# A change to a kernel

A Trainium2 kernel in raw Bass. Each change is traced through the code before it is run; then its result is given, and at the end why.

## The inputs

The reference program's inputs, by name, type and shape:

~~~text
x: float32 [3125, 256]
src: int32 [100000]
dst: int32 [100000]
edge_attr_32: float32 [100000, 32]
edge_type_3: int32 [100000]
L0_gnn_W_layer: float32 [256, 256]
L0_gnn_b_layer: float32 [256]
L0_gnn_w_a1: float32 [1, 256]
L0_gnn_b_a1: float32 [1]
L0_gnn_w_a2: float32 [1, 256]
L0_gnn_b_a2: float32 [1]
L0_ffn_attention_mask: float32 [8, 1, 1, 256]
L0_ffn_wr: float32 [256, 1]
L0_ffn_br: float32 [1]
L0_ffn_w1: float32 [256, 1024]
L0_ffn_b1: float32 [1024]
L0_ffn_w2: float32 [1024, 256]
L0_ffn_b2: float32 [256]
L1_gnn_weights: float32 [3, 3, 256, 256]
L1_gnn_roots: float32 [3, 256, 256]
L1_gnn_biases: float32 [3, 256]
L1_gnn_edge_w: float32 [32, 256]
L1_gnn_edge_b: float32 [256]
L1_ffn_Wr: float32 [256, 8]
L1_ffn_br: float32 [8]
L1_ffn_W1: float32 [8, 256, 512]
L1_ffn_b1: float32 [8, 512]
L1_ffn_W2: float32 [8, 512, 256]
L1_ffn_b2: float32 [8, 256]
L1_ffn_gamma: float32 [256]
L1_ffn_beta: float32 [256]
~~~

## The kernel

This version passes the check below. Parts that the changes do not touch are left out, as marked.

~~~python
import math
from contextlib import ExitStack
import concourse.bass as bass
from concourse import mybir
FP32 = mybir.dt.float32
BF16 = mybir.dt.bfloat16
FP16 = mybir.dt.float16
INT32 = mybir.dt.int32
ALU = mybir.AluOpType
ACT = mybir.ActivationFunctionType
X_AXIS = mybir.AxisListType.X
ds = bass.ds
P = 128
N = 3125
D = 256
# ... lines 16 to 19 left out
EP, EC = 125, 800
R = 3
F_ATTR = 32
# ... lines 23 to 25 left out
NE, FE = 8, 512
HID = 1024
BKT_A, BKT_B = NT, R * NT
def slots_tiles(buckets):
    return -(-((E + buckets * (P - 1)) // P) // 8) * 8
TA, TB = slots_tiles(BKT_A), slots_tiles(BKT_B)
QB = TB // 4
TURN = 8
# ... lines 34 to 43 stand in the diff
    ctx = ExitStack()
    with ctx:
        def sb(name, shape, dt=FP32):
            return ctx.enter_context(nc.sbuf_tensor(name, shape, dt))[:]
        sems = {}
        def S(name):
            if name not in sems:
                sems[name] = ctx.enter_context(nc.semaphore(name))
            return sems[name]
# ... lines 53 to 58 left out
        def landed_before(l, h):
            return (64 * turns_G(h) if h < 5 else 0) + l * 64 * ((TB // 4 - h + XG - 1) // XG)
        def fed_before(l, h):
            staged = 2 * 16 * (EC // 80) if h >= 4 else 0
            return staged + (0 if l is None else (16 * turns_A(h) if h < 4 else 0) + l * 16 * turns(h))
        def dram(name, shape, dt=FP32):
            return nc.dram_tensor(name, shape, dt, kind="Internal").ap()
        def due(value):
            return not isinstance(value, int) or value > 0
        class Steps:
            def __init__(self, eng, name):
                self.eng, self.name, self.n = eng, name, 0
            def did(self, ins):
                ins.then_inc(S(self.name), 1)
                self.n += 1
            def settle(self):
                self.eng.wait_ge(S(self.name), self.n)
            def run(self, ins):
                self.did(ins)
                self.settle()
        def looped(eng, n, body):
            body(0)
            with eng.Fori(1, n - 1) as i:
                body(i)
            body(n - 1)
        x_mem = sb("x_mem", [P, NT * D])
        x_sb = x_mem.rearrange("p (t d) -> p t d", d=D)
        xnt_mem = sb("xnt_mem", [P, NT * D + NT * HC])
# ... lines 87 to 89 left out
        acc_mem = sb("acc_mem", [P, (BKT_B + 1) * AC])
        acc = acc_mem.rearrange("p (w c) -> p w c", c=AC)
        sort_mem = sb("sort_mem", [P, 7 * EC])
        keyA, keyB = (sort_mem[:EP, k * EC // 2:(k + 1) * EC // 2].bitcast(BF16) for k in range(2))
        dstm, segp = (sort_mem[:EP, (1 + k) * EC:(2 + k) * EC] for k in range(2))
# ... lines 95 to 101 stand in the diff
            v = z_mem[:, lo:lo + n]
            return v if dt == FP32 else v.bitcast(dt)
        iota = sb("iota", [P, P])
        iota_col = sb("iota_col", [P, 1])
        iota_b = sb("iota_b", [P, P], BF16)
        ident = sb("ident", [P, P])
        ident_b = sb("ident_b", [P, P], BF16)
# ... lines 109 to 113 left out
        small = sb("small", [P, 512])
# ... lines 115 to 127 left out
        winge = acc_mem[:, o:o + TB]; o += TB
# ... lines 129 to 134 left out
        lone = acc_mem[:EP, o:o + 2 * 256].bitcast(FP16).rearrange("p (h k s) -> p h k s", h=2, k=4); o += 2 * 256
        lput = acc_mem[:EP, o:o + 2 * 512].bitcast(FP16).rearrange("p (h k v s) -> p h k v s", h=2, k=4, v=2); o += 2 * 512
        acc_end = (BKT_B + 1) * AC
        assert o <= acc_end, o
# ... lines 139 to 153 stand in the diff
        tone = xn_mem[:EP, o:o + 8 * TA // 2].bitcast(FP16).rearrange("p (h k t) -> p h k t", h=2, k=4)
# ... lines 155 to 198 left out
        real = small[:, 457:458]
        b1_sb = small[:, 460:468]
        br_sb = small[:, 468:469]
        low = z(0, P)
# ... lines 203 to 216 stand in the diff
        flat = sort_mem[:, 8 * D:16 * D].rearrange("p (h m d) -> p h m d", h=2, m=4)
        inv = small[:, 320:395]
        biased = z(5000, D)
        gate = small[:, 0:64]
# ... lines 221 to 232 left out
        BODIES = EC // 20
# ... lines 234 to 240 left out
        def _(sp):
# ... lines 242 to 262 left out
            def keep(i, quads=10):
                for j in range(quads):
                    h, turn = j % 5, 2 * i + j // 5
# ... lines 266 to 270 left out
            sp.wait_ge(S("addr_ready"), BODIES)
            for u in range(2):
                sp.wait_ge(S(f"edges_stored{u}"), BODIES // 2 * 16)
            def stage_edges(n):
                for u in range(4):
                    if due(n * 320):
                        sp.wait_ge(S(f"edges_put{u}"), n * 320)
                        sp.sem_inc(S("passed"), 1)
                    i = 4 * n + u
                    sp.dma_start(stB[:EP, u, :, :].rearrange("p c w -> p (c w)"),
# ... lines 281 to 289 stand in the diff
            for l in range(LAYERS):
# ... lines 291 to 297 left out
            recs = recB_d.rearrange("(p t) w -> p (t w)", p=P)
            for l in range(LAYERS):
# ... lines 300 to 305 left out
                        .then_inc(S("state_stored"), 16)
# ... lines 307 to 327 stand in the diff
            sp.dma_start(x_sb, x2_d.rearrange("(t p) d -> p t d", p=P)).then_inc(S("x2_moved"), 16)
# ... lines 329 to 356 left out
        def _(pool):
# ... lines 358 to 378 left out
            def gather_h(i, quads=10):
                for j in range(quads):
                    h, turn, Q = j % 5, 2 * i + j // 5, 10 * i + j
                    if due(turn * 16):
                        pool.wait_ge(S(f"kept{h}"), turn * 16)
# ... lines 384 to 386 left out
                    pool.sem_inc(S("passed_pool"), 1)
                    for k in range(4):
                        pool.indirect_dma_start(
                            out=pay[:, h, k, :], out_offset=None, in_=h_d,
# ... lines 391 to 397 stand in the diff
                for u in range(4):
                    pool.wait_ge(S(f"fed{4 + u}"), n * 32 + 32)
                    pool.sem_inc(S("passed_pool"), 1)
# ... lines 401 to 404 left out
            pool.wait_ge(S("filled"), 16 * (-(-(TB // 8) // 27)))
            looped(pool, BODIES // 4, scatter_edges)
            for l in range(LAYERS):
# ... lines 408 to 417 left out
                def gather_x(i, quads=TURN):
                    for h in range(quads):
# ... lines 420 to 424 left out
                        for k in range(4):
                            pool.indirect_dma_start(
                                out=xg[h % XG][:, k, :], out_offset=None, in_=x_d,
                                in_offset=bass.IndirectOffsetOnAxis(ap=reci[h][:, k, W_SRC:W_SRC + 1], axis=0))\
                                .then_inc(S(f"landed{h % XG}"), 16)
# ... lines 430 to 432 left out
        def _(act):
            a = nc.scalar
            attr = t["edge_attr_32"].rearrange("(p e) f -> p (e f)", e=EC)
            def sqrt_of_var(n):
                if due(n):
                    act.wait_ge(S("var_ready"), n)
# ... lines 439 to 445 stand in the diff
                nb = s["nb"]
                act.wait_ge(S("base_ready"), s["n"] + 1)
                for k in range(3):
                    act.dma_start(s["base_d"][k, :].rearrange("(k j b) -> j k b", j=100, b=nb),
                                  base_p[k][:100, :8 * nb].rearrange("j (k b) -> j k b", b=nb)).then_inc(S("base_stored"), 16)
                act.wait_ge(S("base_stored"), s["n"] * 48 + 48)
            def load_rows(i, h):
                if due(4 * i + 2 * h - 2):
# ... lines 454 to 473 stand in the diff
            store_base(SORT_B)
# ... lines 475 to 477 left out
            def put_values(Q, h):
# ... lines 479 to 481 left out
                for k in range(4):
                    c = ds(4 * Q + k, 1)
                    a.activation(lput[:, h, k, 0, :], lone[:, h, k, :], ACT.Copy, scale=dstm[:, c]).then_inc(S("values_put"), 1)
# ... lines 485 to 489 left out
            def stage_quad(Q, h, turn):
                if due(Q - 4):
                    act.wait_ge(S("v_ready"), Q - 4)
                if due(turn * 64):
                    act.wait_ge(S(f"landed{h}"), turn * 64)
                act.sem_inc(S("passed"), 1)
                a.activation(gidx[:, h, :], recA[:, ds(Q * 4, 4), 0], ACT.Copy).then_inc(S("act_stepG"), 1)
                a.activation(gseg[:, h, :], recA[:, ds(Q * 4, 4), 1], ACT.Copy).then_inc(S("act_stepG"), 1)
                act.wait_ge(S("act_stepG"), Q * 2 + 2)
                act.sem_inc(S("passed"), 1)
                act.sem_inc(S("gidx_staged"), 1)
            def gather_side(n):
                for u in range(2):
# ... lines 503 to 512 stand in the diff
                        for h in range(2):
# ... lines 514 to 530 stand in the diff
                act.wait_ge(S("oneh_turned"), Q + 1)
                if due(Q - 1):
                    act.wait_ge(S("am_ready"), Q - 1)
                a.activation(onet[:, h, :, :].rearrange("p k s -> p (k s)"), bank[h], ACT.Copy)\
                    .then_inc(S("onet_ready"), 1)
            def weigh(Q, h, n):
# ... lines 537 to 539 left out
                act.wait_ge(S(f"fed{h}"), fed_before(None, h) + n * 16 + 16)
# ... lines 541 to 597 left out
            for u in range(2):
                act.wait_ge(S(f"edges_stored{u}"), BODIES // 2 * 16)
# ... lines 600 to 604 left out
            act.dma_start(w_row, tok_d.broadcast_to([P, NP_])).then_inc(S("router_row"), 16)
            act.wait_ge(S("mod_w_loaded"), 48)
            hidden(0, ACT.Gelu_apprx_tanh)
            sqrt_of_var(3)
# ... lines 609 to 628 stand in the diff
                act.wait_ge(S("flushed_b"), l * TB + TB)
                a_flat = lambda tt, h: [
                    a.activation(flat[:, h, r, :], acc_mem[:, ds((tt + r * NT) * AC, D)], ACT.Copy,
                                 scale=inv[:, ds(tt + r * NT, 1)]) for r in range(R)
                ] + [a.activation(flat[:, h, 3, :], xn_mem[:, ds(tt * D, D)], ACT.Copy)]
                def flatten(tt, h):
                    if due(2 * tt - 2):
                        act.wait_ge(S("flat_turned"), l * 2 * NT + 2 * tt - 2)
                    act.sem_inc(S("passed"), 1)
# ... lines 638 to 654 left out
        def _(pe):
            m = nc.tensor
            pe.wait_ge(S("const_ready"), 1)
            def count(s):
                nb, cols, n_ = s["nb"], s["cols"], s["n"]
# ... lines 660 to 672 left out
                for half in range(2):
                    pe.wait_ge(S("rows_copied"), n_ * 2 + half + 1)
                    G = s["bodies"] * 2
                    for c in range(cols):
                        last = m.transpose(bank[2 + half][:nb, c * G:(c + 1) * G], prod[half][:G, c * nb:(c + 1) * nb],
# ... lines 678 to 682 left out
                for k in range(8):
                    last = m.transpose(bank[3][:100, k * nb:(k + 1) * nb] if k * nb + nb <= 512 else
# ... lines 685 to 818 left out
            def turn_all(n, ready):
                for tt in range(NT):
# ... lines 821 to 823 left out
                    for k in range(2):
                        last = m.transpose(bank[tt % 2][:, k * P:(k + 1) * P], xn[:, tt, k * P:(k + 1) * P], ident)
                    last.then_inc(S("xn_all"), 1)
            def two_products(n):
                def up(c, m_):
                    for j in range(8):
                        if due(c * 8 + j - 3):
                            pe.wait_ge(S("hid_ready"), n * 56 + c * 8 + j - 3)
                        for k in range(2):
                            last = m.matmul(bank[j % 4][:, :m_], w1_sb[:, k, j * P:(j + 1) * P], xt[:, k, ds(c * 512, m_)],
                                            start=(k == 0), stop=(k == 1))
                        last.then_inc(S("up_done"), 1)
                def down(c, h, m_):
                    pe.wait_ge(S("hid_ready"), n * 56 + c * 8 + 8)
                    for q in range(m_ // P):
                        if due(c * 4 + q - 3):
                            pe.wait_ge(S("tok_added"), n * NT + c * 4 + q - 3)
                        for j in range(8):
                            last = m.matmul(bank[4 + q][:, :D], hid_sb[:, h, j, q * P:(q + 1) * P], w2_sb[:, j, :],
# ... lines 843 to 858 left out
            m.transpose(bank[7][:NT, :P], tok_w, ident).then_inc(S("router_pe"), 1)
# ... lines 860 to 862 left out
            for l in range(LAYERS):
                if l == 0:
                    pe.wait_ge(S("edge_w_ready"), 1)
# ... lines 866 to 909 stand in the diff
                    pe.wait_ge(S("flat_ready"), l * NT + tt + 1)
                    if due(2 * tt - 2):
                        pe.wait_ge(S("turn_copied"), l * 2 * NT + 2 * tt - 2)
                    for b in range(2):
                        for r in range(4):
                            last = m.transpose(bank[2 * h + b][:, r * P:(r + 1) * P],
                                               flat[:, h, 2 * b + r // 2, (r % 2) * P:(r % 2 + 1) * P], ident)
                        last.then_inc(S("flat_turned"), 1)
                def apply(tt, h):
# ... lines 919 to 921 left out
                    o_ = bank[4 + h][:, :D]
                    for r in range(8):
                        last = m.matmul(o_, turned[:, h, r * P:(r + 1) * P], lw[:, l, r, :], start=(r == 0), stop=(r == 7))
# ... lines 925 to 939 left out
            for k in range(2):
                last = m.matmul(bank[6][0:1, 0:NE], small[:, 490 + k:491 + k], wr_sb[:, k, :], start=(k == 0), stop=(k == 1))
# ... lines 942 to 948 left out
        def _(dve):
# ... lines 950 to 973 left out
            def count(s):
# ... lines 975 to 990 left out
                G = s["bodies"] * 2
# ... lines 992 to 1027 left out
                st.run(v.tensor_tensor(base_p[2][:100, full], base_r[:100, full], base_p[1][:100, full], ALU.subtract))
                dve.sem_inc(S("base_ready"), 1)
                dve.wait_ge(S("win_summed"), n_ + 1)
# ... lines 1031 to 1038 stand in the diff
                    dve.wait_ge(S("ranked"), q + 1)
                    v.tensor_tensor(prod[k % 2][:, :10 * BKT_A], bank[k % 2][:EP, :10 * BKT_A],
                                    hot(SORT_A, k, q)[:EP], ALU.mult).then_inc(S("rank_masked"), 1)
# ... lines 1042 to 1046 left out
                v.tensor_scalar(slotf[:, ds(i * 40, 40)], slotg[:, :40], 0.0, None, ALU.add).then_inc(S("slots_kept"), 1)
# ... lines 1048 to 1054 left out
            def late_onehots(i):
                for k in range(4):
                    kr = hot_late(k)[:EP].rearrange("p (c b) -> p c b", b=BKT_B)
# ... lines 1058 to 1068 stand in the diff
                v.tensor_tensor(prodL[k % 2][:, :5 * BKT_B], bank[2 + k % 2][:EP, :5 * BKT_B],
                                hot_late(k)[:EP], ALU.mult).then_inc(S("rank_masked"), 1)
                dve.wait_ge(S("rank_masked"), GROUPS_A + q + 1)
# ... lines 1072 to 1081 stand in the diff
                v.tensor_copy(slot_i, slotgL).then_inc(S("slots_kept"), 1)
                dve.wait_ge(S("slots_kept"), kept + i * 3 + 1)
                v.tensor_single_scalar(row_i, slot_i, 127, ALU.bitwise_and).then_inc(S("slots_kept"), 1)
                v.tensor_single_scalar(slot_i, slot_i, 7, ALU.logical_shift_right).then_inc(S("slots_kept"), 1)
# ... lines 1086 to 1148 left out
            dve.sem_inc(S("htab_ready"), 1)
# ... lines 1150 to 1187 left out
                    dve.sem_inc(S("passed"), 1)
                v.tensor_reduce(vmax[:, ds(Q * 4, 4)], bank[h].rearrange("p (k e) -> p k e", k=4), X_AXIS, ALU.max)\
                    .then_inc(S("v_maxed"), 1)
            def select(Q, h, g_, turn):
# ... lines 1192 to 1195 left out
                for k in range(4):
                    last = v.tensor_scalar(vsel[:, h, k, :], iota, gseg[:, g_, k:k + 1], pay[:, g_, k, HC - 1:HC],
                                           ALU.is_equal, ALU.mult)
                last.then_inc(S("v_ready"), 1)
                v.tensor_scalar(recA[:, ds(Q * 4, 4), 0], pay[:, g_, :, HC - 1], 0.0, None, ALU.add).then_inc(S("a2_kept"), 1)
                if not (isinstance(Q, int) and Q == 0):
                    maxima(Q - 1, 1 - h)
            def gather_side(n):
# ... lines 1204 to 1210 stand in the diff
                    late_group(i, 1)
# ... lines 1212 to 1218 stand in the diff
            looped(dve, BODIES // 2, gather_side)
            select(5 * BODIES, 0, 0, BODIES)
            select(5 * BODIES + 1, 1, 1, BODIES)
# ... lines 1222 to 1228 left out
            for c, src in enumerate((ta1, tm)):
                st.run(v.tensor_copy(tbl[:, :, c, 0], src))
                st.run(v.tensor_tensor(src, src, tbl[:, :, c, 0], ALU.subtract))
# ... lines 1232 to 1248 stand in the diff
                v.tensor_tensor(seg1[:, h, :, :], iota.rearrange("p (a s) -> p a s", a=1).broadcast_to([P, 4, P]),
                                recA[:, ds(Q * 4, 4), 1:2].broadcast_to([P, 4, P]), ALU.is_equal)\
# ... lines 1251 to 1255 left out
            def logit_sum(Q, h):
                am = amv[:, h, 0:8].rearrange("p (k c) -> p k c", c=2)
                dve.wait_ge(S("am_read"), Q + 1)
                v.tensor_tensor(amv[:, h, 8:12], am[:, :, 0], recA[:, ds(Q * 4, 4), 0], ALU.add).then_inc(S("lin_step"), 1)
# ... lines 1260 to 1263 left out
            def logit_less(Q, h):
                am = amv[:, h, 0:8].rearrange("p (k c) -> p k c", c=2)
                dve.wait_ge(S("lin_step"), Q * 2 + 2)
                v.tensor_tensor(amv[:, h, 12:16], amv[:, h, 8:12], am[:, :, 1], ALU.subtract).then_inc(S("logit_ready"), 1)
# ... lines 1268 to 1272 left out
            def attend(i, quads=4):
                for h in range(quads):
                    Q = 4 * i + h
# ... lines 1276 to 1283 stand in the diff
                        onehot(Q + 3, (h + 3) % 4)
# ... lines 1285 to 1307 stand in the diff
            st.run(v.reciprocal(rs, rs))
            for tt in range(NT):
                st.did(v.scalar_tensor_tensor(x_sb[:, tt, :], acc[:, tt, :D], rs[:, tt:tt + 1], x_sb[:, tt, :],
                                              ALU.mult, ALU.add))
            st.settle()
            dve.sem_inc(S("x1_ready"), 1)
# ... lines 1314 to 1336 left out
            for tt in range(NT):
# ... lines 1338 to 1349 left out
                st.run(v.scalar_tensor_tensor(y, y, cf, xn[:, tt, :], ALU.mult, ALU.add))
                st.run(v.tensor_tensor(x_sb[:, tt, :], x_sb[:, tt, :], y, ALU.add))
# ... lines 1352 to 1371 stand in the diff
            for l in range(LAYERS):
                if l:
                    dve.wait_ge(S("flat_ready"), (l - 1) * NT + NT)
# ... lines 1375 to 1416 stand in the diff
                    st.run(v.reciprocal(inv, inv))
                dve.sem_inc(S("inv_ready"), 1)
# ... lines 1419 to 1472 left out
            G = lambda a_, b_: gate[0:1, a_:b_]
# ... lines 1474 to 1553 left out
~~~

## The check

Each version is built for the chip and then run in the instruction-level simulator with its race detector on. The run must end, and the outputs must be finite and agree with the reference within bounds. A version can fail by a data race, a semaphore race, a deadlock, NaN or inf, wrong values, a read of memory that it has not written, or a refusal by the build. The simulator fills memory that was never written with NaN and refuses most reads of bytes that still belong to an earlier tile.

## Change 1, to the kernel above

~~~diff
--- before.py
+++ after.py
@@ -34,10 +34,9 @@
 XG = 8
 assert TB // 4 % TURN == 6
 assert TA // 4 == EC // 4 + 2
-W_SRC, W_SEG = 50, 51
-RW = 52
+W_SRC, W_SEG = 32, 33
+RW = 34
 MID = N // 2
-KA = 3 * F_ATTR + 3
 HC = D + 2
 AC = D + 1
 def build(nc, t, out):
@@ -95,7 +94,7 @@
         itemB = sort_mem[:EP, 3 * EC:5 * EC].rearrange("p (c e) -> p c e", c=2)
         tileA = sort_mem[:EP, 5 * EC:6 * EC]
         addrB = sort_mem[:, 6 * EC:7 * EC].bitcast(INT32)
-        winpA, winpB = sb("winpA", [1, TA // 2], INT32), sb("winpB", [1, TB // 2], INT32)
+        winpA, winpB = sb("winpA", [1, TA // 4], INT32), sb("winpB", [1, TB // 4], INT32)
         z_mem = sb("z_mem", [P, 5500])
         def z(lo, n, dt=FP32):
             assert lo + n <= 5500
@@ -139,15 +138,16 @@
         held = xnt_mem[:, 0:BKT_A * EC // 2].bitcast(BF16)
         o = NT * D
         attr_in = xnt_mem[:EP, o:o + 2 * 640].rearrange("p (h c f) -> p h c f", h=2, f=F_ATTR); o += 2 * 640
-        attr_r = xnt_mem[:EP, o:o + 640].rearrange("p (c f) -> p c f", f=F_ATTR); o += 640
         erec_mem = xnt_mem[:EP, o:o + 40 * RW]; o += 40 * RW
-        erec, erecb = (m_.rearrange("p (h c w) -> p h c w", h=2, c=20) for m_ in (erec_mem, erec_mem.bitcast(BF16)))
+        erec = erec_mem.rearrange("p (h c w) -> p h c w", h=2, c=20)
         kringL = xnt_mem[:, o:o + 4 * 192].bitcast(BF16).rearrange("p (k c) -> p k c", k=4); o += 4 * 192
         prodL = [xnt_mem[:EP, o + k * 384:o + (k + 1) * 384] for k in range(2)]; o += 2 * 384
         slotgL = xnt_mem[:EP, o:o + 20]; o += 20
         slot_i, row_i = (xnt_mem[:EP, o + k * 20:o + (k + 1) * 20].bitcast(INT32) for k in range(2)); o += 40
         assert o <= NT * D + NT * HC
-        bank = [ctx.enter_context(nc.psum_tensor(f"bank{k}", [P, 512], FP32))[:] for k in range(8)]
+        banks = ctx.enter_context(nc.psum_tensor("banks", [P, 8 * 512], FP32))[:]
+        bank = [banks[:, 512 * k:512 * (k + 1)] for k in range(8)]
+        proj = banks[:, 0:2048].rearrange("p (k n) -> p k n", k=4)
         o = 0
         recA = xn_mem[:, o:o + 2 * TA].rearrange("p (t c) -> p t c", c=2); o += 2 * TA
         winA = xn_mem[:, o:o + TA]; o += TA
@@ -203,14 +203,20 @@
         w_turn = z(P, P)
         lw = xt_mem[:, 0:LAYERS * 8 * D].rearrange("p (l m d) -> p l m d", l=LAYERS, m=8)
         rec_mem = [x_mem[:, 16 * D + k * 4 * RW:16 * D + (k + 1) * 4 * RW] for k in range(TURN)]
-        rec, recb, reci = ([(m_ if dt == FP32 else m_.bitcast(dt)).rearrange("p (k w) -> p k w", k=4) for m_ in rec_mem]
-                           for dt in (FP32, BF16, INT32))
-        at = z(512, 512, BF16).rearrange("p (h n) -> p h n", h=2)
+        rec, reci = ([(m_ if dt == FP32 else m_.bitcast(dt)).rearrange("p (k w) -> p k w", k=4) for m_ in rec_mem]
+                     for dt in (FP32, INT32))
+        at = z(512, 256).rearrange("p (h n) -> p h n", h=2)
         oneh = z(1024, 1024).rearrange("p (h k s) -> p h k s", h=2, k=4)
         msg = z(2048, 8 * AC).rearrange("p (h k c) -> p h k c", h=2, k=4)
-        we = z(4104, 3 * 128, BF16).rearrange("p (m d) -> p m d", m=3)
-        we_f = z(4488, D)
-        we_r = z(4744, D)
+        we = z(4240, D)
+        wb = z(4496, 128, BF16)
+        one16 = z(4624, 64, BF16)
+        be_f = z(4688, D)
+        be_r = z(768, D)
+        attc = z(768, 256).rearrange("p (h n) -> p h n", h=2)
+        be_p = [z(256 + 128 * k, 128, BF16) for k in range(2)]
+        winB = sort_mem[0:1, 16 * D:16 * D + TB].bitcast(INT32)
+        winB4 = winB.rearrange("p (a b) -> p a b", b=4)
         xg = [m_[:, k * 4 * D:(k + 1) * 4 * D].rearrange("p (k d) -> p k d", k=4)
               for m_ in (sort_mem, x_mem) for k in range(4)]
         turned = sort_mem[:, 0:8 * D].rearrange("p (h n) -> p h n", h=2)
@@ -281,9 +287,9 @@
                                  edge_d[:, ds(i * 20 * RW, 20 * RW)]).then_inc(S(f"fed{4 + u}"), 16)
                     sp.dma_start(stB_i[:EP, u, :], addrB[:EP, ds(i * 20, 20)]).then_inc(S(f"fed{4 + u}"), 16)
             looped(sp, BODIES // 4, stage_edges)
-            for k in range(3):
-                sp.dma_start(we_f[32 * k:32 * k + 32, :], t["L1_gnn_edge_w"]).then_inc(S("edge_w_loaded"), 16)
-            sp.dma_start(we_f[96:99, :], t["L1_gnn_edge_b"].rearrange("(a d) -> a d", a=1).broadcast_to([3, D]))\
+            for k in range(4):
+                sp.dma_start(we[32 * k:32 * k + 32, :], t["L1_gnn_edge_w"]).then_inc(S("edge_w_loaded"), 16)
+            sp.dma_start(be_f, t["L1_gnn_edge_b"].rearrange("(a d) -> a d", a=1).broadcast_to([P, D]))\
                 .then_inc(S("edge_w_loaded"), 16)
             sp.wait_ge(S("x2_ready"), 1)
             sp.dma_start(x2_d.rearrange("(t p) d -> p t d", p=P), x_sb).then_inc(S("x2_moved"), 16)
@@ -307,21 +313,14 @@
                 if l == 0:
                     sp.wait_ge(S("edge_w_ready"), 1)
                     sp.wait_ge(S("x2_moved"), 16)
-                def feed(i, quads=TURN):
-                    for h in range(quads):
-                        Q = TURN * i + h
-                        if due(i):
-                            sp.wait_ge(S("rec_turned"), l * QB + Q - TURN + 1)
-                            sp.sem_inc(S("passed"), 1)
-                            sp.wait_ge(S(f"landed{h % XG}"), landed_before(l, h % XG) + (i * (TURN // XG) + h // XG) * 64
-                                       - (TURN // XG - 1) * 64)
-                            sp.sem_inc(S("passed"), 1)
-                            sp.wait_ge(S("seg_ready"), l * QB + Q - TURN + 1)
-                            sp.sem_inc(S("passed"), 1)
-                        sp.dma_start(rec[h].rearrange("p k w -> p (k w)"),
-                                     recs[:, ds(Q * 4 * RW, 4 * RW)]).then_inc(S(f"fed{h}"), 16)
-                looped(sp, TB // 4 // TURN, feed)
-                feed(TB // 4 // TURN, TB // 4 % TURN)
+                for Q in range(QB):
+                    h = Q % TURN
+                    if Q >= TURN:
+                        sp.wait_ge(S("attr_packed"), l * QB + Q - TURN + 1)
+                        sp.wait_ge(S(f"landed{h}"), landed_before(l, h) + Q // TURN * 64)
+                        sp.wait_ge(S("seg_ready"), l * QB + Q - TURN + 1)
+                    sp.dma_start(rec[h].rearrange("p k w -> p (k w)"),
+                                 recs[:, Q * 4 * RW:(Q + 1) * 4 * RW]).then_inc(S(f"fed{h}"), 16)
             sp.wait_ge(S("multiplied"), LAYERS * 2 * QB)
             sp.wait_ge(S("seg_ready"), LAYERS * QB)
             sp.wait_ge(S("rec_turned"), LAYERS * QB)
@@ -391,7 +390,6 @@
                             in_offset=bass.IndirectOffsetOnAxis(ap=gidx[:, h, k:k + 1], axis=0))\
                             .then_inc(S(f"landed{h}"), 16)
             pool.wait_ge(S("h_stored"), 16)
-            g.memset(erecb[:, :, :, 96:100], 1.0).then_inc(S("p_const"), 1)
             looped(pool, TA // 40, gather_h)
             gather_h(TA // 40, TA // 4 % 10)
             def scatter_edges(n):
@@ -439,7 +437,9 @@
                 a.activation(sd, sd, ACT.Sqrt).then_inc(S("std_ready"), 1)
             def load_attr(i, h):
                 if due(i - 1):
-                    act.wait_ge(S("attr_rest"), i - 1)
+                    act.wait_ge(S("attr_hi"), 3 * i - 3)
+                    if not isinstance(i, int):
+                        act.sem_inc(S("passed"), 1)
                 act.dma_start(attr_in[:, h, :, :].rearrange("p c f -> p (c f)"),
                               attr[:, ds(i * 640, 640)]).then_inc(S(f"attr_loaded{h}"), 16)
             def store_base(s):
@@ -454,20 +454,18 @@
                     act.wait_ge(S("ranked"), GROUPS_A + 4 * i + 2 * h - 2)
                 rows = baseB_d[:, ds((2 * i + h) * 10 * BKT_B, 10 * BKT_B)].rearrange("s (k c) -> s k c", k=2)
                 act.dma_start(kringL[EP:, 2 * h:2 * h + 2, :5 * BKT_B], rows).then_inc(S(f"row{h}"), 16)
-            def split_attr(i, h, n):
+            def make_records(i, h, n):
                 act.wait_ge(S(f"attr_loaded{h}"), n * 16 + 16)
                 if due(n):
                     act.wait_ge(S(f"edges_stored{h}"), n * 16)
-                a.activation(erecb[:, h, :, 0:32], attr_in[:, h, :, :], ACT.Copy).then_inc(S("attr_hi"), 1)
+                a.activation(erec[:, h, :, 0:F_ATTR], attr_in[:, h, :, :], ACT.Copy).then_inc(S("attr_hi"), 1)
                 a.activation(erec[:, h, :, W_SRC].bitcast(INT32), itemB[:, 0, ds(i * 20, 20)].bitcast(INT32), ACT.Copy)\
                     .then_inc(S("attr_hi"), 1)
                 a.activation(erec[:, h, :, W_SEG], itemB[:, 1, ds(i * 20, 20)], ACT.Copy).then_inc(S("attr_hi"), 1)
-            def split_middle(i, h):
-                act.wait_ge(S("attr_rest"), i + 1)
-                a.activation(erecb[:, h, :, 32:64], attr_r, ACT.Copy).then_inc(S("attr_mid"), 1)
             def store_edges(i, h):
-                act.wait_ge(S("attr_split"), i + 1)
                 act.wait_ge(S("attr_hi"), 3 * i + 3)
+                if not isinstance(i, int):
+                    act.sem_inc(S("passed"), 1)
                 act.dma_start(edge_d[:, ds(i * 20 * RW, 20 * RW)],
                               erec[:, h, :, :].rearrange("p c w -> p (c w)")).then_inc(S(f"edges_stored{h}"), 16)
             act.wait_ge(S("p_const"), 12)
@@ -503,10 +501,8 @@
                     i = 2 * n + u
                     first, last = isinstance(i, int) and i == 0, isinstance(i, int) and i == BODIES - 1
                     stage_quad(5 * i, 0, i)
-                    if not first:
-                        split_middle(i - 1, 1 - u)
-                        if not last:
-                            load_attr(i + 1, 1 - u)
+                    if not first and not last:
+                        load_attr(i + 1, 1 - u)
                     stage_quad(5 * i + 1, 1, i)
                     stage_quad(5 * i + 2, 2, i)
                     if not first:
@@ -514,17 +510,16 @@
                             load_rows(i, h)
                         store_edges(i - 1, 1 - u)
                     stage_quad(5 * i + 3, 3, i)
-                    split_attr(i, u, n)
+                    make_records(i, u, n)
                     stage_quad(5 * i + 4, 4, i)
             act.wait_ge(S("recA_made"), 4)
-            act.wait_ge(S("p_const"), 13)
+            act.wait_ge(S("h_stored"), 16)
             load_attr(0, 0)
             load_attr(1, 1)
             load_rows(0, 0)
             load_rows(0, 1)
             looped(act, BODIES // 2, gather_side)
             stage_quad(5 * BODIES, 0, BODIES)
-            split_middle(BODIES - 1, 1)
             stage_quad(5 * BODIES + 1, 1, BODIES)
             store_edges(BODIES - 1, 1)
             def turned_onehot(Q, h):
@@ -609,20 +604,29 @@
             for l in range(LAYERS):
                 def copy_attr(Q, h):
                     act.wait_ge(S("rec_turned"), l * QB + Q + 1)
-                    if due(2 * Q - 2):
-                        act.wait_ge(S("projected"), l * 2 * QB + 2 * Q - 2)
-                    a.activation(at[:KA, h, :], bank[h][:KA, 0:256].bitcast(BF16), ACT.Copy).then_inc(S("attr_ready"), 1)
+                    if due(Q - 1):
+                        act.wait_ge(S("projected"), l * QB + Q - 1)
+                    a.activation(at[:, h % 2, :], bank[4][:, h % 4 * P:(h % 4 + 1) * P], ACT.Copy).then_inc(S("attr_ready"), 1)
+                def pack_attr(Q, h, n):
+                    act.wait_ge(S(f"fed{h}"), fed_before(l, h) + n * 16 + 16)
+                    if due(Q - 1):
+                        act.wait_ge(S("rec_turned"), l * QB + Q - 1)
+                    a.activation(attc[:, h % 2, :].rearrange("p (k f) -> p k f", k=4), rec[h][:, :, 0:F_ATTR], ACT.Copy)                        .then_inc(S("attr_packed"), 1)
                 def relu_msg(i, quads=TURN):
                     for h in range(quads):
                         Q = TURN * i + h
-                        if quads == TURN or h + 2 < quads:
-                            copy_attr(Q + 2, h % 2)
                         for j in range(2):
                             act.wait_ge(S("multiplied"), l * 2 * QB + 2 * Q + j + 1)
                             mm = msg[:, h % 2, 2 * j:2 * j + 2, :D]
                             a.activation(mm, mm, ACT.Relu).then_inc(S("msg_ready"), 1)
-                copy_attr(0, 0)
-                copy_attr(1, 1)
+                        if quads == TURN or h + 2 < quads:
+                            copy_attr(Q + 2, h + 2)
+                        if quads == TURN or h + 3 < quads:
+                            pack_attr(Q + 3, (h + 3) % TURN, i + (h + 3) // TURN)
+                for q in range(3):
+                    pack_attr(q, q, 0)
+                    if q < 2:
+                        copy_attr(q, q)
                 looped(act, TB // 4 // TURN, relu_msg)
                 relu_msg(TB // 4 // TURN, TB // 4 % TURN)
                 act.wait_ge(S("inv_ready"), l + 1)
@@ -866,44 +870,41 @@
                     pe.wait_ge(S("tok_added"), NT)
                 else:
                     pe.wait_ge(S("updated"), (l - 1) * NT + NT)
-                def turn(Q, h, n):
-                    if due(Q - 1):
-                        pe.wait_ge(S("attr_ready"), l * QB + Q - 1)
-                    pe.wait_ge(S(f"fed{h}"), fed_before(l, h) + n * 16 + 16)
+                def turn(Q):
+                    if Q:
+                        pe.wait_ge(S("attr_ready"), l * QB + Q)
+                    pe.wait_ge(S("attr_packed"), l * QB + Q + 1)
+                    m.transpose(bank[4][:, Q % 4 * P:(Q % 4 + 1) * P], attc[:, Q % 2, :], ident).then_inc(S("rec_turned"), 1)
+                def project(Q):
+                    pe.wait_ge(S("attr_ready"), l * QB + Q + 1)
+                    if Q:
+                        pe.wait_ge(S("multiplied"), l * 2 * QB + 2 * Q)
                     for k in range(4):
-                        last = m.transpose(bank[h % 2][:KA, 0:256].bitcast(BF16)[:, k * P:(k + 1) * P],
-                                           recb[h][:, k, 0:KA], ident_b)
-                    last.then_inc(S("rec_turned"), 1)
-                def sums(Q, h):
+                        rows = slice(32 * k, 32 * k + 32)
+                        m.matmul(proj[:, k, :D], one16[rows, :], wb[rows, :], start=True, stop=False)
+                    for k in range(4):
+                        rows = slice(32 * k, 32 * k + 32)
+                        last = m.matmul(proj[:, k, :D], at[rows, Q % 2, :], we[rows, :], start=False, stop=True)
+                    last.then_inc(S("projected"), 1)
+                def sums(Q):
                     pe.wait_ge(S("seg_ready"), l * QB + Q + 1)
                     for k in range(4):
-                        pe.wait_ge(S("msg_ready"), l * 2 * QB + 2 * Q + k // 2 + 1)
-                        if due(Q * 4 + k - 3):
-                            pe.wait_ge(S("flushed_b"), l * TB + Q * 4 + k - 3)
-                        m.matmul(bank[4 + k][:, :AC], oneh[:, h, k, :], msg[:, h, k, :], start=True, stop=True)\
+                        tile = 4 * Q + k
+                        if k % 2 == 0:
+                            pe.wait_ge(S("msg_ready"), l * 2 * QB + 2 * Q + k // 2 + 1)
+                        if tile >= 3:
+                            pe.wait_ge(S("flushed_b"), l * TB + tile - 2)
+                        m.matmul(bank[5 + tile % 3][:, :AC], oneh[:, Q % 2, k, :], msg[:, Q % 2, k, :], start=True, stop=True)\
                             .then_inc(S("summed"), 1)
-                def edges(i, quads=TURN):
-                    for h in range(quads):
-                        Q = TURN * i + h
-                        pe.wait_ge(S("attr_ready"), l * QB + Q + 1)
-                        for j in range(2):
-                            if due(2 * Q + j - 1):
-                                pe.wait_ge(S("multiplied"), l * 2 * QB + 2 * Q + j - 1)
-                            for k in (2 * j, 2 * j + 1):
-                                o_ = bank[2 + j][:, (k % 2) * D:(k % 2 + 1) * D]
-                                m.matmul(o_, at[:KA, h % 2, k * P:(k + 1) * P], we[:KA, 0, :], start=True, stop=False)
-                                m.matmul(o_, at[:KA, h % 2, k * P:(k + 1) * P], we[:KA, 1, :], start=False, stop=False)
-                                last = m.matmul(o_, at[:KA, h % 2, k * P:(k + 1) * P], we[:KA, 2, :], start=False, stop=True)
-                            last.then_inc(S("projected"), 1)
-                        if quads == TURN or h + 2 < quads:
-                            turn(Q + 2, (h + 2) % TURN, i + (h + 2) // TURN)
-                        if not (isinstance(i, int) and Q == 0):
-                            sums(Q - 1, (h - 1) % 2)
-                turn(0, 0, 0)
-                turn(1, 1, 0)
-                looped(pe, TB // 4 // TURN, edges)
-                edges(TB // 4 // TURN, TB // 4 % TURN)
-                sums(TB // 4 - 1, 1)
+                turn(0)
+                turn(1)
+                for Q in range(QB):
+                    project(Q)
+                    if Q:
+                        sums(Q - 1)
+                    if Q + 2 < QB:
+                        turn(Q + 2)
+                sums(QB - 1)
                 pe.wait_ge(S("layer_w_loaded"), 16 * 13)
                 pe.wait_ge(S("flushed_b"), l * TB + TB)
                 def turn_flat(tt, h):
@@ -1031,8 +1032,12 @@
                 w = winbc
                 st.did(v.tensor_scalar(w[:, :512], bank[5][:, :], float(nb), None, ALU.min))
                 st.run(v.tensor_scalar(w[:, 512:T], bank[6][:, :T - 512], float(nb), None, ALU.min))
-                pair = w[0:1, :T].rearrange("p (a b) -> p a b", b=2)
-                st.run(v.scalar_tensor_tensor(s["winp"], pair[:, :, 1], nb + 1.0, pair[:, :, 0], ALU.mult, ALU.add))
+                four = w[0:1, :T].rearrange("p (a b) -> p a b", b=4)
+                upper = winge[0:1, :T // 4].bitcast(INT32)
+                st.did(v.scalar_tensor_tensor(s["winp"], four[:, :, 1], 128.0, four[:, :, 0], ALU.mult, ALU.add))
+                st.run(v.scalar_tensor_tensor(upper, four[:, :, 3], 128.0, four[:, :, 2], ALU.mult, ALU.add))
+                st.run(v.tensor_single_scalar(upper, upper, 14, ALU.logical_shift_left))
+                st.run(v.tensor_tensor(s["winp"], s["winp"], upper, ALU.bitwise_or))
             def rank_A(i):
                 for k in range(4):
                     q = i * 4 + k
@@ -1058,11 +1063,6 @@
                     io = iota_b[:EP, 0:BKT_B].rearrange("p (a b) -> p a b", a=1).broadcast_to([EP, 5, BKT_B])
                     ky = keyB[:, ds((i * 4 + k) * 5, 5)].rearrange("p (c a) -> p c a", a=1).broadcast_to([EP, 5, BKT_B])
                     v.tensor_tensor(kr, io, ky, ALU.is_equal).then_inc(S("onehot2"), 1)
-            def late_rest(i, h):
-                dve.wait_ge(S("attr_hi"), 3 * i + 1)
-                if due(i):
-                    dve.wait_ge(S("attr_split"), i)
-                v.tensor_tensor(attr_r, attr_in[:, h, :, :], erecb[:, h, :, 0:32], ALU.subtract).then_inc(S("attr_rest"), 1)
             def late_group(i, k):
                 q = i * 4 + k
                 dve.wait_ge(S("ranked"), GROUPS_A + q + 1)
@@ -1072,10 +1072,6 @@
                 v.tensor_reduce(slotgL[:, k * 5:(k + 1) * 5],
                                 prodL[k % 2][:, :5 * BKT_B].rearrange("p (c b) -> p c b", b=BKT_B),
                                 X_AXIS, ALU.add).then_inc(S("rank_summed"), 1)
-            def late_low(i, h):
-                dve.wait_ge(S("attr_mid"), i + 1)
-                v.tensor_tensor(erecb[:, h, :, 64:96], attr_r, erecb[:, h, :, 32:64], ALU.subtract)\
-                    .then_inc(S("attr_split"), 1)
             def late_address(i):
                 kept = SORT_A["bodies"]
                 dve.wait_ge(S("rank_summed"), GROUPS_A + i * 4 + 4)
@@ -1204,7 +1200,6 @@
                 for u in range(2):
                     i = 2 * n + u
                     select(5 * i, u, 0, i)
-                    late_rest(i, u)
                     late_onehots(i)
                     select(5 * i + 1, 1 - u, 1, i)
                     late_group(i, 0)
@@ -1212,7 +1207,6 @@
                     select(5 * i + 2, u, 2, i)
                     late_group(i, 2)
                     late_group(i, 3)
-                    late_low(i, u)
                     select(5 * i + 3, 1 - u, 3, i)
                     late_address(i)
                     select(5 * i + 4, u, 4, i)
@@ -1232,17 +1226,24 @@
                 st.run(v.tensor_copy(tbl[:, :, c, 1], src))
                 st.run(v.tensor_tensor(tbl[:, :, c, 2], src, tbl[:, :, c, 1], ALU.subtract))
             dve.sem_inc(S("tbl_ready"), 1)
-            def window_pair(Q, j, winp):
-                return dve.value_load(winp[0:1, ds(Q * 2 + j, 1)])
-            def flush(Q, k, pair, base, banks, summed, flushed, off):
-                w = pair % base if k % 2 == 0 else pair // base
+            def windows(Q, winp, base):
+                packed = dve.value_load(winp[0:1, ds(Q, 1)])
+                return [nc.s_assert_within((packed >> (7 * k)) & 127 if k else packed & 127, 0, base - 1,
+                                           skip_runtime_bounds_check_because="the windows are clamped to the spare one as they are packed") * AC
+                        for k in range(4)]
+            def offsets(Q):
+                return nc.values_load_multi_w_load_instructions(
+                    winB[0:1, 4 * Q:4 * Q + 4], [mybir.EngineType.DVE], min_val=0, max_val=BKT_B * AC,
+                    skip_runtime_bounds_check_because="the windows are clamped to the spare one as they are packed")[1]
+            def flush(Q, k, wins, bank_, summed, flushed, off):
                 if due(Q * 4 + k):
                     dve.wait_ge(flushed, off + Q * 4 + k)
-                dve.wait_ge(summed, off + Q * 4 + k + 1)
-                a_ = acc_mem[:, ds(w * AC, AC)]
-                v.tensor_tensor(a_, a_, bank[banks + k][:, :AC], ALU.add).then_inc(flushed, 1)
-            def flush_A(Q, k, pair):
-                flush(Q, k, pair, BKT_A + 1, 3, S("att_summed"), S("flushed"), 0)
+                if k % 2 == 0:
+                    dve.wait_ge(summed, off + Q * 4 + k + 2)
+                a_ = acc_mem[:, ds(wins[k], AC)]
+                v.tensor_tensor(a_, a_, bank_[:, :AC], ALU.add).then_inc(flushed, 1)
+            def flush_A(Q, k, wins):
+                flush(Q, k, wins, bank[3 + k], S("att_summed"), S("flushed"), 0)
             def onehot(Q, h):
                 if due(4 * Q - 12):
                     dve.wait_ge(S("att_summed"), 4 * Q - 12)
@@ -1276,8 +1277,8 @@
                     first = isinstance(i, int) and Q == 0
                     more = quads == 4 or h + 1 < quads
                     if not first:
-                        pair = window_pair(Q - 1, 0, winpA)
-                        flush_A(Q - 1, 0, pair)
+                        wins = windows(Q - 1, winpA, BKT_A + 1)
+                        flush_A(Q - 1, 0, wins)
                     if more:
                         logit_parts(Q + 1, (h + 1) % 2)
                     if quads == 4 and not (isinstance(i, int) and Q == TA // 16 * 4 - 1):
@@ -1285,23 +1286,22 @@
                     if more:
                         logit_sum(Q + 1, (h + 1) % 2)
                     if not first:
-                        flush_A(Q - 1, 1, pair)
+                        flush_A(Q - 1, 1, wins)
                     if more:
                         logit_leak(Q + 1, (h + 1) % 2)
-                    if not first:
-                        pair = window_pair(Q - 1, 1, winpA)
                     if more:
                         logit_less(Q + 1, (h + 1) % 2)
                     if not first:
-                        flush_A(Q - 1, 2, pair)
-                        flush_A(Q - 1, 3, pair)
+                        flush_A(Q - 1, 2, wins)
+                        flush_A(Q - 1, 3, wins)
             for q in range(3):
                 onehot(q, q)
             logit(0, 0)
             looped(dve, TA // 16, attend)
             attend(TA // 16, TA // 4 % 4)
+            wins = windows(TA // 4 - 1, winpA, BKT_A + 1)
             for k in range(4):
-                flush_A(TA // 4 - 1, k, window_pair(TA // 4 - 1, k // 2, winpA))
+                flush_A(TA // 4 - 1, k, wins)
             dve.wait_ge(S("flushed"), TA)
             st.run(v.tensor_scalar(rs, acc[:, 0:NT, D], 0.0, None, ALU.is_equal))
             st.run(v.tensor_tensor(rs, rs, acc[:, 0:NT, D], ALU.add))
@@ -1352,20 +1352,26 @@
                 norm_stats(x_sb, tt)
             st.settle()
             dve.sem_inc(S("x2_ready"), 1)
-            dve.wait_ge(S("edge_w_loaded"), 64)
-            st.run(v.tensor_copy(we[:KA, 0, :], we_f[:KA, :]))
-            st.run(v.tensor_tensor(we_r[:KA, :], we_f[:KA, :], we[:KA, 0, :], ALU.subtract))
-            st.run(v.tensor_copy(we[:KA, 1, :], we_r[:KA, :]))
-            st.run(v.tensor_tensor(we[:KA, 2, :], we_r[:KA, :], we[:KA, 1, :], ALU.subtract))
+            dve.wait_ge(S("edge_w_loaded"), 80)
+            st.did(v.memset(one16, 1.0))
+            st.run(v.tensor_copy(wb, be_f))
+            st.run(v.tensor_tensor(be_r, be_f, wb, ALU.subtract))
+            st.run(v.tensor_copy(be_p[0], be_r))
+            st.run(v.tensor_tensor(be_p[1], be_r, be_p[0], ALU.subtract))
+            row = small[:, 0:1].bitcast(INT32)
+            st.run(v.tensor_copy(row, iota_col))
+            st.run(v.tensor_single_scalar(row, row, 31, ALU.bitwise_and))
+            st.run(v.tensor_copy(small[:, 1:2], row))
+            for c in range(3):
+                st.run(v.tensor_scalar(small[:, 2 + c:3 + c], small[:, 1:2], float(c), None, ALU.is_equal))
+            st.run(v.tensor_scalar(wb, wb, small[:, 2:3], None, ALU.mult))
             for c in range(2):
-                msk = small[:, 0:1]
-                st.run(v.tensor_scalar(msk, iota_col, float(97 + c), None, ALU.is_equal))
-                st.run(v.tensor_scalar(we_r[:KA, :], we[:KA, 1 + c, :], msk[:KA], None, ALU.mult))
-                st.run(v.tensor_scalar(msk, iota_col, float(97 + c), None, ALU.not_equal))
-                st.run(v.scalar_tensor_tensor(we[:KA, 0, :], we[:KA, 0, :], msk[:KA], we_r[:KA, :], ALU.mult, ALU.add))
-            st.did(v.memset(we[96:KA, 1:3, :], 0.0))
+                st.run(v.scalar_tensor_tensor(wb, be_p[c], small[:, 3 + c:4 + c], wb, ALU.mult, ALU.add))
             st.did(v.memset(msg[:, :, :, D:AC], 1.0))
             dve.wait_ge(S("acc_zeroed"), 1)
+            for k in range(4):
+                st.run(v.tensor_scalar(winB4[:, :, k], winpB, 7 * k, 127, ALU.logical_shift_right, ALU.bitwise_and))
+            st.did(v.tensor_scalar(winB, winB, float(AC), None, ALU.mult))
             st.settle()
             dve.sem_inc(S("edge_w_ready"), 1)
             layer_norm(3, xn, "state_ready", stats_made=True, group=5)
@@ -1375,42 +1381,37 @@
                     st.did(v.memset(acc_mem[:, 38 * AC:], 0.0))
                     dve.wait_ge(S("acc_half"), l - 1 + 1)
                     st.settle()
-                def flush_B(Q, k, pair):
-                    flush(Q, k, pair, BKT_B + 1, 4, S("summed"), S("flushed_b"), l * TB)
-                def compare(Q, h, n):
-                    if due(4 * Q - 4):
-                        dve.wait_ge(S("summed"), l * TB + 4 * Q - 4)
-                    dve.wait_ge(S(f"fed{h}"), fed_before(l, h) + n * 16 + 16)
-                    v.tensor_tensor(oneh[:, h % 2, :, :], iota.rearrange("p (a s) -> p a s", a=1).broadcast_to([P, 4, P]),
+                def flush_B(Q, k, wins):
+                    flush(Q, k, wins, bank[5 + (4 * Q + k) % 3], S("summed"), S("flushed_b"), l * TB)
+                def compare(Q):
+                    h = Q % TURN
+                    dve.wait_ge(S(f"fed{h}"), fed_before(l, h) + Q // TURN * 16 + 16)
+                    v.tensor_tensor(oneh[:, Q % 2, :, :], iota.rearrange("p (a s) -> p a s", a=1).broadcast_to([P, 4, P]),
                                     rec[h][:, :, W_SEG:W_SEG + 1].broadcast_to([P, 4, P]), ALU.is_equal)\
                         .then_inc(S("seg_ready"), 1)
-                def multiply(Q, h, j, i):
-                    dve.wait_ge(S(f"landed{h % XG}"), landed_before(l, h % XG) + (i * (TURN // XG) + h // XG) * 64 + 64)
-                    dve.wait_ge(S("projected"), l * 2 * QB + 2 * Q + j + 1)
-                    if due(4 * Q - 4):
-                        dve.wait_ge(S("summed"), l * TB + 4 * Q - 4)
-                    v.tensor_tensor(msg[:, h % 2, 2 * j:2 * j + 2, :D], bank[2 + j].rearrange("p (k d) -> p k d", k=2),
-                                    xg[h % XG][:, 2 * j:2 * j + 2, :], ALU.mult).then_inc(S("multiplied"), 1)
-                def edges(i, quads=TURN):
-                    for h in range(quads):
-                        Q = TURN * i + h
-                        first = isinstance(i, int) and Q == 0
-                        multiply(Q, h, 0, i)
-                        if not first:
-                            pair = window_pair(Q - 1, 0, winpB)
-                            flush_B(Q - 1, 0, pair)
-                        multiply(Q, h, 1, i)
-                        if not first:
-                            flush_B(Q - 1, 1, pair)
-                        compare(Q, h, i)
-                        if not first:
-                            pair = window_pair(Q - 1, 1, winpB)
-                            flush_B(Q - 1, 2, pair)
-                            flush_B(Q - 1, 3, pair)
-                looped(dve, TB // 4 // TURN, edges)
-                edges(TB // 4 // TURN, TB // 4 % TURN)
+                def multiply(Q, j):
+                    h = Q % XG
+                    if j == 0:
+                        dve.wait_ge(S(f"landed{h}"), landed_before(l, h) + Q // XG * 64 + 64)
+                        if Q > 1:
+                            dve.wait_ge(S("summed"), l * TB + 4 * Q - 4)
+                        dve.wait_ge(S("projected"), l * QB + Q + 1)
+                    v.tensor_tensor(msg[:, Q % 2, 2 * j:2 * j + 2, :D], proj[:, 2 * j:2 * j + 2, :D],
+                                    xg[h][:, 2 * j:2 * j + 2, :], ALU.mult).then_inc(S("multiplied"), 1)
+                for Q in range(QB):
+                    multiply(Q, 0)
+                    multiply(Q, 1)
+                    if Q:
+                        wins = offsets(Q - 1)
+                        flush_B(Q - 1, 0, wins)
+                        flush_B(Q - 1, 1, wins)
+                    compare(Q)
+                    if Q:
+                        flush_B(Q - 1, 2, wins)
+                        flush_B(Q - 1, 3, wins)
+                wins = offsets(QB - 1)
                 for k in range(4):
-                    flush_B(TB // 4 - 1, k, window_pair(TB // 4 - 1, k // 2, winpB))
+                    flush_B(QB - 1, k, wins)
                 dve.wait_ge(S("flushed_b"), l * TB + TB)
                 if l == 0:
                     st.run(v.tensor_scalar(inv, acc[:, 0:BKT_B, D], 1.0, None, ALU.max))
~~~

### Trace

1. Hunks, in order.
- Constants: `W_SRC, W_SEG = 32, 33`, `RW = 34`, `KA` gone.
- `winpA/winpB` shrink to TA//4, TB//4.
- `attr_r`, `erecb` go; `bank` becomes slices of one PSUM tensor; `proj` views banks 0-3.
- z_mem is re-cut (`at`, `we`, `wb`, `one16`, `be_*`, `attc`); `winB` is added in sort_mem.
- SP: edge weights load as 4 blocks plus the bias; `feed` is unrolled and waits `attr_packed`.
- Pool: memset with its `p_const` increment removed.
- ACT: `make_records`, `pack_attr`, changed waits.
- PE: `turn`, `project`, `sums` with banks 4, 0-3, 5-7.
- DVE: packing of four windows, `windows`/`offsets`, `flush` waiting on tile pairs, bias split, unrolled layer loop.

2. Sizes. EP*EC = 100000 edges; NT = 25, BKT_B = 75; (100000+75*127)//128 = 855, rounded to TB = 856; QB = 214 and 214 % 8 = 6, matching the assert. z columns: `be_p` 256-512, `at` 512-768, `attc` and `be_r` 768-1024, `oneh` to 2048, `msg` to 4104, `we` 4240-4496, `wb` to 4624, `one16` to 4688, `be_f` to 4944. Only `be_r`/`attc` overlap: `be_r` is last read before `edge_w_ready`, and `attc` is first written after `fed`, which SP issues after `wait_ge(S("edge_w_ready"), 1)`.

3. `we` and `be_f` are loaded early, right after `stage_edges`, at columns whose older users are left out (the old early load covered 4488-4744 only). Could an attention buffer live in 4240-4488 or 4744-4944? The printed lines show no such buffer; the place stays unseen.

4. Packing. Windows are at most 75 < 128. w1*128+w0 is at most 16383, exact in fp32; `upper` shifted by 14 stays under 2^28 and is a raw-bit shift, then OR. `upper` lies in `winge`, after `wait_ge(S("win_summed"), n_ + 1)`. `st.did` followed by `st.run` waits for both writes.

5. `winB`: sort_mem columns 4096-4952, past `xg`, `flat` and `turned` (all end at 4096 or before), within 5600. It overlaps addrB columns 0-152, read by the stage DMAs of bodies 0 to 7. Can DVE overwrite one still in flight? SP waits `edges_put{u}` at n*320 before each later trip, so trips 0 and 1 are consumed before the edge-weight DMAs are issued, and DVE waits `edge_w_loaded` 80 first: 4*16+16. Closed. The tileA overlap belongs to the earlier sort, whose remaining lines are unseen. Offsets reach 75*257 = 19275, plus 257 = 19532 = 76*257, exactly the end of acc_mem.

6. Records. Body i loads attributes i+1 after `attr_hi >= 3*i`; records i-1 gave exactly that. `store_edges(i-1)` waits 3i, all three writes. Bodies 0 and 1 are loaded before the loop, and body BODIES-2 loads the last. Every word 0..33 of a record is written, so the dropped ones column leaves no hole.

7. Waits removed with `late_rest`: DVE's waits on `attr_hi` and `attr_split`. Does `late_onehots(0)` now write kringL while the h table is being stored from xnt_mem? `select(5*i, ...)` precedes it and consumes `pay`, whose gathers pool issues only after `wait_ge(S("h_stored"), 16)`; select's own wait line is left out but it must cover the landing. For later bodies, kringL reuse is covered by `late_group(i-1,k)` waiting `ranked`, for PE's read, and `rank_masked`, for DVE's own. ACT's `p_const` 13 is replaced by `h_stored` itself, which is the order attr_in needs.

8. Layer pipeline, first trips. ACT: pack 0, copy 0 (rec_turned 1), pack 1, copy 1, pack 2 (rec_turned 1). PE: turn 0, turn 1 (attr_ready 1, attr_packed 2), project 0, turn 2 (attr_ready 2, attr_packed 3). No cycle.
Middle trip Q: project(Q) needs `multiplied` 2Q, then sums(Q-1) needs seg_ready Q and msg_ready 2Q, then turn(Q+2) needs copy Q+1 and pack Q+2, both made in ACT's trip Q-1. ACT's trip Q relus, then copies Q+2 after that turn. DVE multiplies Q after projected Q+1, before flushing Q-1; PE projects Q before sums(Q-1), so that order agrees.
Last trips: ACT's tail of 6 copies while h+2<6 and packs while h+3<6, so all 214 are made.

9. Sum banks. Tile t writes bank 5+t%3 after `flushed_b >= t-2`, so tile t-3 is flushed. `flush` at k=0 waits for tiles 4Q, 4Q+1; the second needs flushed 4Q-1, the previous quad's third tile, already done. At k=2, tile 4Q+3 needs flushed 4Q+1, made by k=0. No deadlock and no shared bank in use.

10. Slots. `attc` slot: pack Q waits rec_turned Q-1, i.e. turn Q-2 done. `at` slot: copy Q waits projected Q-1, i.e. project Q-2. Bank 4: turn Q waits attr_ready Q, so ACT has finished reading the bank before any column of it is rewritten. `msg` and `oneh` slots: summed 4Q-4 covers quad Q-2. `rec[h]`: SP waits attr_packed, landed, seg_ready for Q-8, which are all readers. Layer 1 starts behind `updated`, so banks 4 and 5 are read out.

11. Projection. Row 32k+f of `at` is feature f of subtile k; lhsT [32,128] against `we` rows of the same strip. Bias: rows 0, 1, 2 of each strip hold the high, middle and low bf16 parts, summed by ones. Do four row tiles collide? The Trainium skill's PSUM page says different row tiles may not use one bank at once; strip k writes bank k only. Each bank's start=True comes first in issue order, so the accumulation is right. Start partitions 0/32/64/96 are the positions its TensorE page allows. `multiply` reads two banks through one PSUM operand, which is legal on VectorE.

12. Attention flush: k=0 now waits for two sums. PE's sums lines are left out; with banks 3..6 one per k, tile 1 should not need flush 0, but the surrounding order is unseen. The register use of 214 unrolled `offsets` loads per layer also rests on the builder.

13. Weighing. No printed line yields a race, cycle or wrong value. The riskiest new access is the `winB` write over addrB, closed by `edges_put` and `edge_w_loaded` 80. Residual doubt lies in the early `we`/`be_f` loads into z_mem and in register allocation; a failure there would most likely be a race or a build refusal. A pass is forecast.

Verdict before the run: it passes the check (chance of passing: 71 in 100).

### Result

The version passed the check. It also gave the right result on a Trainium2 chip.

## Why change 1 passed

A near version failed with a data race:

~~~text
RaceCondition: Single-core race (core 0)
WRITE(xnt_mem) without proper synchronization with prior op READ(xnt_mem) that updates h_stored to 16, but this WRITE only waited on h_stored >= 0. Both are SDMA packets (numbered per (queue, engine) ring, over the whole run, in the order their producers registered them): prior is packets on HWDGE queue of SP (qSPDynamicHW) engines 0,1,2,3,4,5,6,7,8,9,10,11,12,13,14,15 (#15 on engine 0); current is packets on HWDGE queue of Activation (qActDynamicHW) engines 0,1,2,3,4 (#7 on engine 0): different DMA queues, and nothing but a waited semaphore orders packets across queues. Remedy: wait the earli [cut]
[cut]
~~~

From that version to this one:

~~~diff
--- before.py
+++ after.py
@@ -514,4 +514,5 @@
                     stage_quad(5 * i + 4, 4, i)
             act.wait_ge(S("recA_made"), 4)
+            act.wait_ge(S("h_stored"), 16)
             load_attr(0, 0)
             load_attr(1, 1)
~~~

The place closest to breaking is the first `load_attr`. `attr_in` lies in `xnt_mem`, the tensor that, by the message, is read by the SP-queue DMA whose completion raises `h_stored` to 16.

In the kernel before, ACT got its order through Pool: `pool.wait_ge(S("h_stored"), 16)`, then the `erecb` memset with `.then_inc(S("p_const"), 1)`, then ACT's `act.wait_ge(S("p_const"), 13)`. The ones column is gone, so the memset and its count go too. `load_attr` waits only under `if due(i - 1)`, so the calls for bodies 0 and 1 wait for nothing themselves.

This version puts `act.wait_ge(S("h_stored"), 16)` before them. The near version differs by that line alone, and its message says the Activation write "only waited on h_stored >= 0". The pair is likely the h-table store and a first `load_attr`: 125 partitions give 5 engines, matching engines 0 to 4, while the 3-partition `load_rows` does not fit.

The deciding rule is in the message and on the skill's DMA page: queues are not ordered, and only a waited completion semaphore orders two DMAs on different queues.

The trace in hindsight. The forecast was right. Step 7 decided it: "ACT's `p_const` 13 is replaced by `h_stored` itself, which is the order attr_in needs". That is the line the near version lacked, although the weighing named `winB` as the riskiest access.

The recounted figures hold: 856 tiles, 214 quads, 80 for `edge_w_loaded`, 19532 columns, 2+208+4 copies and 3+208+3 packs.

The result settles for this run step 3's doubt about the early `we` and `be_f` loads, and step 12's about registers and the attention sums. Those rested on left-out lines or the builder, as did step 7's reading of `late_onehots` and of select's wait.

To carry over. When an edit removes an instruction whose increment another engine waited on, list what that count also carried, such as a DMA's completion, and check that the waiting engine now waits on that DMA's own semaphore, or on another count that carries its completion, before its first unguarded write.
